# A change to a kernel

A Trainium2 kernel in Tile. Each change is traced through the code before it is run; then its result is given, and at the end why.

## The inputs

From the reference program:

~~~python
kernel_name = 'mk_gps_d1_gnn_r16_367c94'
~~~

The reference program's inputs, by name, type and shape:

~~~text
x: float32 [6250, 256]
src: int32 [100000]
dst: int32 [100000]
edge_weight: float32 [100000]
L0_gnn_W: float32 [256, 256]
L0_gnn_b: float32 [256]
L0_gnn_gamma: float32 [256]
L0_gnn_beta: float32 [256]
L0_mix_Wq: float32 [256, 256]
L0_mix_Wkv: float32 [512, 256]
L0_mix_Wproj: float32 [256, 256]
L0_mix_bproj: float32 [256]
L0_ffn_gate_w: float32 [256, 16]
L0_ffn_gate_b: float32 [16]
L0_ffn_w1: float32 [16, 256, 512]
L0_ffn_b1: float32 [16, 512]
L0_ffn_w2: float32 [16, 512, 256]
L0_ffn_b2: float32 [16, 256]
L0_ffn_gamma: float32 [256]
L0_ffn_beta: float32 [256]
~~~

## The kernel

This version passes the check below. Parts that the changes do not touch are left out, as marked.

~~~python
import heapq
from contextlib import ExitStack
import concourse.bass as bass
import concourse.tile as tile
from concourse import mybir
from concourse._compat import with_exitstack
from concourse.bass import IndirectOffsetOnAxis
from concourse.masks import make_identity
F32 = mybir.dt.float32
BF = mybir.dt.bfloat16
I32 = mybir.dt.int32
I16 = mybir.dt.int16
AF = mybir.ActivationFunctionType
OP = mybir.AluOpType
AX = mybir.AxisListType
P = 128
N = 6250
D = 256
NT = (N + P - 1) // P
NFULL = N // P
GRP = 4
NG = (NT + GRP - 1) // GRP
HEAD = 32
EPS = 1e-5
E_ALL = 100000
EP = 125
EC = E_ALL // EP
BLK = 256
NB = (E_ALL + NT * (BLK - 1)) // BLK
NCOL = NB * BLK // P
DEGC = 8
NE = 16
F = 512
FJ = F // P
KB = (2 * N + NE * (BLK - 1)) // BLK
WROW = 2 * F + FJ * D + FJ + D
def rows(t):
    return min(P, N - t * P)
def bucket(nc, pool, psum, key, n_buckets, n_blocks, pos, blk_of, ones, before):
    v = nc.vector
    p, n = key.shape
    cnt = pool.tile([p, n_buckets], F32, name="cnt")
    one_b = pool.tile([p, n], BF, name="one_b")
    v.memset(one_b, 1.0)
    v.memset(pos, 1.0)
    for t in range(n_buckets):
        hit = pool.tile([p, n], BF, name="hit", bufs=3)
        v.tensor_scalar(hit, key, float(t), None, op0=OP.is_equal, op1=OP.add,
                        accum_out=cnt[:, t:t + 1])
    tot = psum.tile([p, 64], F32, name="tot")
    nc.tensor.matmul(tot[:, :n_buckets], ones[:p, :p], cnt, start=True, stop=True)
    pre = psum.tile([p, 64], F32, name="pre")
    nc.tensor.matmul(pre[:, :n_buckets], before[:p, :p], cnt, start=True, stop=True)
    nblk_i = pool.tile([p, n_buckets], I32, name="nblk_i")
    v.tensor_scalar(nblk_i, tot[:, :n_buckets], float(BLK - 1), None, op0=OP.add)
    v.tensor_scalar(nblk_i, nblk_i, 8, None, op0=OP.logical_shift_right)
    nblk = pool.tile([p, n_buckets], F32, name="nblk")
    v.tensor_copy(nblk, nblk_i)
    first = pool.tile([p, n_buckets], F32, name="first")
    v.tensor_tensor_scan(first, ones[:p, :n_buckets], nblk, 0.0, op0=OP.mult, op1=OP.add)
    v.tensor_sub(first, first, nblk)
    base = pool.tile([p, n_buckets], F32, name="base")
    v.scalar_tensor_tensor(base, first, float(BLK), pre[:, :n_buckets], op0=OP.mult, op1=OP.add)
    for t in range(n_buckets):
        hit = pool.tile([p, n], BF, name="hit", bufs=3)
        v.tensor_scalar(hit, key, float(t), None, op0=OP.is_equal)
        run = pool.tile([p, n], F32, name="run", bufs=2)
        v.tensor_tensor_scan(run, one_b, hit, base[:, t:t + 1], op0=OP.mult, op1=OP.add)
        v.copy_predicated(pos, hit.bitcast(I16), run)
    iota_b = pool.tile([p, n_blocks], F32, name="iota_b")
    nc.gpsimd.iota(iota_b, pattern=[[1, n_blocks]], base=0, channel_multiplier=0,
                   allow_small_or_imprecise_dtypes=True)
    v.memset(blk_of, 0.0)
    for t in range(1, n_buckets):
        v.scalar_tensor_tensor(blk_of, iota_b, first[:, t:t + 1], blk_of, op0=OP.is_ge, op1=OP.add)
CPR = 8
EW = CPR * P
ER = (E_ALL + EW - 1) // EW
NCH = (E_ALL + P - 1) // P
NCA = ER * CPR
PADC = E_ALL - (ER - 1) * EW
NWIN = NCH // CPR + 2
HI = P // 16
HB = 168
LAG = 6
def group_of(c):
    return (c + CPR // 2) // CPR
def load_rows(eng, t, a):
    n = (ER - 2) * EW
    eng.dma_start(t[:ER - 2, :], a[:n].rearrange("(p c) -> p c", p=ER - 2))
    eng.dma_start(t[ER - 2:ER - 1, :], a[n:n + EW].rearrange("(p c) -> p c", p=1))
    eng.dma_start(t[ER - 1:ER, :PADC], a[n + EW:].rearrange("(p c) -> p c", p=1))
class Weave:
    def __init__(self):
        self.steps, self.count = [], 0
    def add(self, at, piece):
        heapq.heappush(self.steps, (at, self.count, piece))
        self.count += 1
    def run(self, slot):
        while self.steps and self.steps[0][0] <= slot:
            at, n, piece = heapq.heappop(self.steps)
            wait = next(piece, None)
            if wait is not None:
                heapq.heappush(self.steps, (slot + wait, n, piece))
@with_exitstack
def gps_layer(ctx: ExitStack, tc: tile.TileContext, x, src, dst, ew, **rest):
    nc = tc.nc
    v = nc.vector
    top = ctx.enter_context(tc.tile_pool(name="top", bufs=1))
    X = top.tile([P, NT, D], F32, name="X")
    rows3 = top.tile([P, 3, EW], F32, name="rows3")
    loc_e, src_e, ew_e = rows3[:ER, 0, :], rows3[:ER, 1, :].bitcast(I32), rows3[:ER, 2, :]
    flag = top.tile([1, 1], I32, name="flag")
    with tc.tile_pool(name="chk", bufs=1) as cp, \
            tc.tile_pool(name="chk_ps", bufs=1, space=bass.MemoryType.PSUM) as cps:
        dst_e = cp.tile([ER, EW], I32, name="dst_e")
        v.memset(dst_e[:, PADC:], N - 50)
        v.memset(ew_e[:, PADC:], 0.0)
        v.memset(src_e[:, PADC:], 0)
        load_rows(nc.sync, dst_e, dst)
        load_rows(nc.scalar, ew_e, ew)
        load_rows(nc.scalar, src_e, src)
        for t0 in range(0, NFULL, 8):
            nc.sync.dma_start(X[:, t0:t0 + 8, :],
                              x[t0 * P:(t0 + 8) * P, :].rearrange("(t p) c -> p t c", p=P))
        nc.sync.dma_start(X[:rows(NFULL), NFULL, :], x[NFULL * P:, :])
        lo = cp.tile([ER, CPR], F32, name="lo")
        nc.gpsimd.iota(lo, pattern=[[P // 2, 2], [0, CPR // 2]], base=-(P // 2), channel_multiplier=P // 2,
                       allow_small_or_imprecise_dtypes=True)
        v.tensor_tensor(loc_e.rearrange("p (j e) -> p j e", j=CPR),
                        dst_e.rearrange("p (j e) -> p j e", j=CPR),
                        lo[:, :, None].to_broadcast([ER, CPR, P]), op=OP.subtract)
        ends = cp.tile([ER, 2], F32, name="ends")
        v.tensor_reduce(ends[:, 0:1], loc_e, axis=AX.X, op=OP.max)
        v.tensor_reduce(ends[:, 1:2], loc_e, axis=AX.X, op=OP.min)
        outside = cp.tile([ER, 2], F32, name="outside")
        v.tensor_scalar(outside[:, 0:1], ends[:, 0:1], float(P), None, op0=OP.is_ge)
        v.tensor_scalar(outside[:, 1:2], ends[:, 1:2], 0.0, None, op0=OP.is_lt)
        one = cp.tile([ER, 1], F32, name="one")
        v.memset(one, 1.0)
        n_out = cps.tile([1, 2], F32, name="n_out")
        nc.tensor.matmul(n_out, one, outside, start=True, stop=True)
        tot = cp.tile([1, 1], F32, name="tot")
        v.tensor_reduce(tot, n_out, axis=AX.X, op=OP.add)
        v.tensor_scalar(flag, tot, 0.0, None, op0=OP.is_equal)
    ok = nc.values_load(flag[0:1, 0:1], min_val=0, max_val=1,
                        skip_runtime_bounds_check_because="a comparison's result")
    with tc.If(ok) as cmp:
        with tc.manual_schedule(engines={mybir.EngineType.PE, mybir.EngineType.DVE, mybir.EngineType.Activation,
                                         mybir.EngineType.SP}):
            windowed_layer(tc, X, rows3, **rest)
    with cmp.Else():
        general_layer(tc, X, src, dst, ew, **rest)
@with_exitstack
def windowed_layer(ctx: ExitStack, tc: tile.TileContext, X, rows3, W, b, gamma, beta, wqT, wkvT, wprojT, bproj,
                   gate_w, gate_b, experts, f_gamma, f_beta, out):
    nc = tc.nc
    v = nc.vector
    act = nc.scalar.activation
    loc_e, src_e, ew_e = rows3[:ER, 0, :], rows3[:ER, 1, :].bitcast(I32), rows3[:ER, 2, :]
    def bcast(ap, n):
        return bass.AP(tensor=ap.tensor, offset=ap.offset, ap=[[0, P], [1, n]])
    keep = ctx.enter_context(tc.tile_pool(name="w_keep", bufs=1))
    dram = ctx.enter_context(tc.tile_pool(name="w_dram", bufs=1, space=bass.MemoryType.DRAM))
    hs = dram.tile([N, D], F32, name="w_hs")
    xslots = dram.tile([KB * BLK, D], F32, name="w_xslots")
    yslots = dram.tile([KB * BLK, D], F32, name="w_yslots")
    def one(shape, name, dt=F32):
        return keep.tile(shape, dt, name=name)
    ident = one([P, P], "ident")
    make_identity(nc, ident)
    iota_row = one([P, P], "iota_row")
    nc.gpsimd.iota(iota_row, pattern=[[1, P]], base=0, channel_multiplier=0,
                   allow_small_or_imprecise_dtypes=True)
    iota_g = one([P, 2, P], "iota_g")
    nc.gpsimd.iota(iota_g[:, 0, :], pattern=[[-P // 2, 2], [1, P // 2]], base=P // 2, channel_multiplier=0,
                   allow_small_or_imprecise_dtypes=True)
    nc.gpsimd.iota(iota_g[:, 1, :], pattern=[[1, P]], base=0, channel_multiplier=0,
                   allow_small_or_imprecise_dtypes=True)
    iota_p = one([P, 1], "iota_p")
    nc.gpsimd.iota(iota_p, pattern=[[0, 1]], base=0, channel_multiplier=1,
                   allow_small_or_imprecise_dtypes=True)
    zero_b = one([P, 512], "zero_b", BF)
    v.memset(zero_b, 0.0)
    ones = one([P, P], "ones")
    v.memset(ones, 1.0)
    eps_t = one([P, 1], "eps_t")
    v.memset(eps_t, EPS)
    dinv = one([P, NT], "dinv")
    rsd = one([P, NT], "rsd")
    nmr = one([P, NT], "nmr")
    mv1 = one([P, NT, 2], "mv1")
    v.memset(mv1, 1.0)
    rs1 = one([P, NT], "rs1")
    nm1 = one([P, NT], "nm1")
    mv2 = one([P, NT, 2], "mv2")
    v.memset(mv2, 1.0)
    rs2 = one([P, NT], "rs2")
    nm2 = one([P, NT], "nm2")
    logits = one([P, NT, NE], "logits")
    w12 = one([P, NT, 2], "w12")
    slot_i = one([P, NT, 2], "slot_i", I32)
    wrow_i = one([P, KB], "wrow_i", I32)
    last = one([P, 2, D], "last")
    loc_t = one([P, NCA], "loc_t")
    w_t = one([P, NCA], "w_t")
    src_t = one([P, NCA], "src_t", I32)
    def stats(pool, mv, src_tile):
        r = src_tile.shape[0]
        st = pool.tile([P, 6], F32, name="bnst", bufs=4)
        v.bn_stats(st[:r], src_tile)
        v.bn_aggr(mv, st[:r])
    def inv_std(pool, rs, var):
        sd = pool.tile([P, rs.shape[1]], F32, name="sd", bufs=2)
        p = rs.shape[0]
        act(sd[:p], var, AF.Sqrt, bias=eps_t[:p], scale=1.0)
        v.reciprocal(rs, sd[:p])
    def minus_mean(nm, mv, rs):
        v.scalar_tensor_tensor(nm, mv[:, :, 0], -1.0, rs, op0=OP.mult, op1=OP.mult)
    with tc.tile_pool(name="deg", bufs=1) as sp, \
            tc.tile_pool(name="deg_ps", bufs=1, space=bass.MemoryType.PSUM) as sps:
        loc_i = sp.tile([P, NCA], I16, name="loc_i")
        def columns(rows_e, outs):
            for h in range(2):
                tp = sps.tile([P, CPR // 2, ER], F32, name="tpe", bufs=2)
                for j in range(CPR // 2):
                    c0 = (h * CPR // 2 + j) * P
                    nc.tensor.transpose(tp[:, j, :], rows_e[:, c0:c0 + P], ident[:ER, :ER])
                for o, copy in outs:
                    copy(o.rearrange("e (p j) -> e j p", j=CPR)[:, h * CPR // 2:(h + 1) * CPR // 2, :], tp)
        columns(loc_e, [(loc_i, v.tensor_copy), (loc_t, nc.scalar.copy)])
        columns(ew_e, [(w_t, nc.scalar.copy)])
        lo_i = sp.tile([P, NCA], I16, name="lo_i")
        hi_i = sp.tile([P, NCA], I16, name="hi_i")
        v.tensor_scalar(lo_i, loc_i, 15, None, op0=OP.bitwise_and)
        v.tensor_scalar(hi_i, loc_i, 4, None, op0=OP.logical_shift_right)
        lo_b = sp.tile([P, NCA], BF, name="lo_b")
        hi_b = sp.tile([P, NCA], BF, name="hi_b")
        v.tensor_copy(lo_b, lo_i)
        v.tensor_copy(hi_b, hi_i)
        w3 = sp.tile([P, 3, NCA], BF, name="w3")
        left = sp.tile([P, NCA], F32, name="left")
        v.tensor_copy(w3[:, 0, :], w_t)
        v.tensor_sub(left, w_t, w3[:, 0, :])
        v.tensor_copy(w3[:, 1, :], left)
        v.tensor_sub(left, left, w3[:, 1, :])
        v.tensor_copy(w3[:, 2, :], left)
        deg = sps.tile([16, 3, 512], F32, name="deg")
        for i in range(3):
            nc.tensor.matmul(deg[:, i, :3 * HB], zero_b[:, :16], zero_b[:, :3 * HB], start=True, stop=False)
        C = NCA // 2
        for c0 in range(0, NCA, C):
            lo1 = sp.tile([P, 16, C], BF, name="lo1", bufs=2)
            for i in range(16):
                v.tensor_scalar(lo1[:, i, :], lo_b[:, c0:c0 + C], float(i), None, op0=OP.is_equal)
            hw = sp.tile([P, HI, 3, C], BF, name="hw", bufs=2)
            for i in range(HI):
                for s in range(3):
                    v.scalar_tensor_tensor(hw[:, i, s, :], hi_b[:, c0:c0 + C], float(i), w3[:, s, c0:c0 + C],
                                           op0=OP.is_equal, op1=OP.mult)
            for c in range(c0, min(c0 + C, NCH)):
                g0 = 4 * group_of(c)
                h0 = g0
                while h0 < g0 + HI:
                    i = h0 // HB
                    h1 = min(g0 + HI, (i + 1) * HB)
                    nc.tensor.matmul(deg[:, i, (h0 - i * HB) * 3:(h1 - i * HB) * 3], lo1[:, :, c - c0],
                                     hw[:, h0 - g0:h1 - g0, :, c - c0].rearrange("p h s -> p (h s)"),
                                     start=False, stop=False)
                    h0 = h1
            if c0 == 0:
                sf = sp.tile([ER, EW], F32, name="sf")
                nc.scalar.copy(sf, src_e)
                columns(sf, [(src_t, nc.scalar.copy)])
        for i in range(3):
            nc.tensor.matmul(deg[:, i, :3 * HB], zero_b[:, :16], zero_b[:, :3 * HB], start=False, stop=True)
        for t in range(NT):
            stats(sp, mv1[:rows(t), t, :], X[:rows(t), t, :])
        inv_std(sp, rs1, mv1[:, :, 1])
        minus_mean(nm1, mv1, rs1)
        spread = sp.tile([16, 8, P], F32, name="spread")
        v.memset(spread, 0.0)
        for a in range(8):
            v.tensor_copy(spread[:, a, a * 16:(a + 1) * 16], ident[:16, :16])
        deg16 = sp.tile([16, 3, HB], F32, name="deg16")
        for i in range(3):
            v.tensor_reduce(deg16[:, i, :], deg[:, i, :3 * HB].rearrange("p (h s) -> p h s", s=3),
                            axis=AX.X, op=OP.add)
        dps = sps.tile([P, NT], F32, name="dps")
        d8 = deg16.rearrange("p i h -> p (i h)")[:, 4:4 + 8 * NT].rearrange("p (t a) -> p t a", a=8)
        for a in range(8):
            nc.tensor.matmul(dps, spread[:, a, :], d8[:, :, a], start=(a == 0), stop=(a == 7))
        sdeg = sp.tile([P, NT], F32, name="sdeg")
        act(sdeg, dps, AF.Sqrt, bias=ones[:, 0:1], scale=1.0)
        v.reciprocal(dinv, sdeg)
        v.tensor_mul(rsd, rs1, dinv)
        minus_mean(nmr, mv1, rsd)
    msg = ctx.enter_context(ExitStack())
    sums = msg.enter_context(tc.tile_pool(name="w_sums", bufs=1))
    AGG = sums.tile([P, NT, D], F32, name="AGG")
    TG = 7
    for t0 in range(0, NT, TG):
        for t in range(t0, t0 + TG):
            r = rows(t)
            if t % 5 < 2:
                act(AGG[:r, t, :], X[:r, t, :], AF.Identity, bias=nmr[:r, t:t + 1], scale=rsd[:r, t:t + 1])
            else:
                v.tensor_scalar(AGG[:r, t, :], X[:r, t, :], mv1[:r, t, 0:1], rsd[:r, t:t + 1],
                                op0=OP.subtract, op1=OP.mult)
        n = min(NFULL, t0 + TG) - t0
        nc.sync.dma_start(hs[t0 * P:(t0 + n) * P, :].rearrange("(t p) c -> p t c", p=P), AGG[:, t0:t0 + n, :])
        if n < TG:
            nc.sync.dma_start(hs[NFULL * P:, :], AGG[:rows(NFULL), NFULL, :])
    wp = msg.enter_context(tc.tile_pool(name="w_wts", bufs=1))
    def weight(ap, n, name):
        w = wp.tile([P, 2, n], F32, name=name)
        nc.scalar.dma_start(w, ap.rearrange("(k p) n -> p k n", p=P))
        return w
    wkv_sb = weight(wkvT, 2 * D, "wkv_sb")
    wq_sb = weight(wqT, D, "wq_sb")
    w_sb = weight(W, D, "w_sb")
    wproj_sb = weight(wprojT, D, "wproj_sb")
    gw = weight(gate_w, NE, "gw")
    par = wp.tile([P, 4, D], F32, name="par")
    for i, a in enumerate((b, gamma, beta, bproj)):
        nc.scalar.dma_start(par[:, i, :], bcast(a, D))
    gb = wp.tile([P, NE], F32, name="gb")
    nc.scalar.dma_start(gb, bcast(gate_b, NE))
    nc.scalar.dma_start(last[:, 0, :], bcast(f_gamma, D))
    nc.scalar.dma_start(last[:, 1, :], bcast(f_beta, D))
    mp = msg.enter_context(tc.tile_pool(name="w_msg", bufs=4))
    aps = msg.enter_context(tc.tile_pool(name="acc_ps", bufs=2, space=bass.MemoryType.PSUM))
    ps = msg.enter_context(tc.tile_pool(name="mix_ps", bufs=6, space=bass.MemoryType.PSUM))
    def bank(name):
        return ps.tile([P, 512], F32, name=name, tag="bank")
    def transposes(dst_ps, src_tile):
        r = src_tile.shape[0]
        for k in range(2):
            nc.tensor.transpose(dst_ps[:, k, :r], src_tile[:, k * P:(k + 1) * P], ident[:r, :r])
    v.tensor_scalar(par[:, 1:3, :], par[:, 1:3, :], 0.5, None, op0=OP.mult)
    heads = wp.tile([P, P], F32, name="heads")
    v.memset(heads, 0.0)
    for h in range(P // HEAD):
        v.memset(heads[h * HEAD:(h + 1) * HEAD, h * HEAD:(h + 1) * HEAD], 1.0)
    zero = wp.tile([P, 2 * D], F32, name="zero")
    v.memset(zero, 0.0)
    zero = zero[:, None, :].to_broadcast([P, 4, 2 * D])
    XA = 4
    xa = []
    for i in range(XA):
        xa.append(wp.tile([P, D + 1], F32, name=f"xa{i}"))
        v.memset(xa[i][:, D:], 1.0)
    M = wp.tile([P, 2, D], F32, name="M")
    ksum = wp.tile([P, D], F32, name="ksum")
    kx = []
    def attend(t):
        r = rows(t)
        xn = xa[t % XA]
        act(xn[:r, :D], X[:r, t, :], AF.Identity, bias=nm1[:r, t:t + 1], scale=rs1[:r, t:t + 1])
        yield 1
        tp = bank("tp").rearrange("p (k c) -> p k c", k=4)
        transposes(tp, xn[:r, :D])
        xnT = mp.tile([P, 2, P], F32, name="xnT", bufs=3)
        nc.scalar.copy(xnT[:, :, :r], tp[:, :2, :r])
        yield 2
        kp = bank("kp")
        for k in range(2):
            nc.tensor.matmul(kp[:r, :D], xnT[:, k, :r], wkv_sb[:, k, :D], start=(k == 0), stop=(k == 1))
        e = mp.tile([P, D], F32, name="e", bufs=3)
        v.tensor_scalar(e[:r], kp[:r, :D], 0.0, None, op0=OP.min)
        act(e[:r], e[:r], AF.Exp)
        yield 2
        kf = mp.tile([P, D], F32, name="kf", bufs=3)
        v.scalar_tensor_tensor(kf[:r], kp[:r, :D], 0.0, e[:r], op0=OP.max, op1=OP.add)
        yield 2
        if t == 0:
            kx.extend((bank("kx0"), bank("kx1")))
        for j in range(2):
            nc.tensor.matmul(kx[j][:, :D + 1], kf[:r, j * P:(j + 1) * P], xn[:r], start=(t == 0), stop=(t == NT - 1))
    def context():
        kxs = wp.tile([P, 2, D + 1], F32, name="kxs")
        for j in range(2):
            v.tensor_copy(kxs[:, j, :], kx[j][:, :D + 1])
        yield 2
        kxT = wp.tile([P, 2, D], F32, name="kxT")
        for j in range(2):
            tp = bank("tp").rearrange("p (k c) -> p k c", k=4)
            transposes(tp, kxs[:, j, :D])
            nc.scalar.copy(kxT[:, :, j * P:(j + 1) * P], tp[:, :2, :])
        diag = wp.tile([P, 2, P], F32, name="diag")
        for j in range(2):
            v.tensor_scalar(diag[:, j, :], ident, kxs[:, j, D:D + 1], None, op0=OP.mult)
        yield 3
        kp = bank("kp")
        for j in range(2):
            nc.tensor.matmul(kp[:, j * P:(j + 1) * P], ones, diag[:, j, :], start=True, stop=True)
        v.tensor_copy(ksum, kp[:, :D])
        cT = bank("cT")
        for j in range(2):
            for k in range(2):
                nc.tensor.matmul(cT[:, j * P:(j + 1) * P], wkv_sb[:, k, D + j * P:D + (j + 1) * P],
                                 kxT[:, k, j * P:(j + 1) * P], start=(k == 0), stop=(k == 1))
        cbd = wp.tile([P, 2, P], F32, name="cbd")
# ... lines 404 to 410 left out
    def residual(ts_):
        n = len(ts_)
        R = [rows(t) for t in ts_]
        mv = mp.tile([P, n, 2], F32, name="mv", bufs=2)
        rs = mp.tile([P, n], F32, name="rs", bufs=2)
        v.memset(mv, 1.0)
        xn, xgT, qh, e, q, h, qT = [], [], [], [], [], [], []
        for i, t in enumerate(ts_):
            r = R[i]
            xn.append(mp.tile([P, D], F32, name="xn", bufs=4))
            act(xn[i][:r], X[:r, t, :], AF.Identity, bias=nm1[:r, t:t + 1], scale=rs1[:r, t:t + 1])
            yield 1
        for i, t in enumerate(ts_):
# ... lines 424 to 427 left out
            xgT.append(mp.tile([P, 4, P], F32, name="xgT", bufs=4))
            nc.scalar.copy(xgT[i][:, :, :r], tp[:, :, :r])
            yield 1
        for i, t in enumerate(ts_):
# ... lines 432 to 437 left out
            e.append(mp.tile([P, D], F32, name="e", bufs=3))
            v.tensor_scalar(e[i][:r], qh[i][:r, :D], 0.0, None, op0=OP.min)
            act(e[i][:r], e[i][:r], AF.Exp)
            h.append(mp.tile([P, D], F32, name="h", bufs=4))
# ... lines 442 to 445 left out
            q.append(mp.tile([P, D], F32, name="q", bufs=3))
            v.scalar_tensor_tensor(q[i][:r], qh[i][:r, :D], 0.0, e[i][:r], op0=OP.max, op1=OP.add)
            qk = mp.tile([P, D], F32, name="qk", bufs=2)
            v.tensor_mul(qk[:r], q[i][:r], ksum[:r])
            den = mp.tile([P, 8], F32, name="den", bufs=2)
# ... lines 451 to 458 left out
            qT.append(mp.tile([P, 2, P], F32, name="qT", bufs=4))
# ... lines 460 to 481 left out
        for i, t in enumerate(ts_):
            r = R[i]
            y = mp.tile([P, D], F32, name="y2", bufs=2)
# ... lines 485 to 487 left out
            yT = mp.tile([P, 2, P], F32, name="yT", bufs=2)
# ... lines 489 to 491 left out
            for k in range(2):
                nc.tensor.matmul(gl[:r, :NE], yT[:, k, :r], gw[:, k, :], start=(k == 0), stop=(k == 1))
            v.tensor_add(logits[:r, t, :], gl[:r, :NE], gb[:r])
    weave = Weave()
    pitch = 3.5
# ... lines 497 to 507 left out
    NROW = 3 * EW // D
    hrows, hots, accs = {}, {}, {}
    slot = 0
    while slot < NCH + LAG or weave.steps:
        c = slot
        if c < NCH:
# ... lines 514 to 517 left out
            hots[c] = mp.tile([P, P], F32, name="hot", bufs=LAG + 4)
# ... lines 519 to 521 left out
        if 0 <= c < NCH:
# ... lines 523 to 525 left out
            if first:
                accs[g] = aps.tile([P, D], F32, name="acc")
# ... lines 528 to 542 left out
    before = one([P, P], "before")
    v.tensor_scalar(before, iota_row, iota_p, None, op0=OP.is_gt)
    with tc.tile_pool(name="w_gate", bufs=1) as gp, \
            tc.tile_pool(name="w_gate_ps", bufs=1, space=bass.MemoryType.PSUM) as gps:
        full = [P, NT, NE]
        ie = iota_row[:, None, :NE].to_broadcast(full)
        key = gp.tile([P, NT, 2], F32, name="key")
        top = gp.tile([P, NT, 2], F32, name="top")
        hit = gp.tile(full, F32, name="top_hit")
        for k in range(2):
            v.tensor_reduce(top[:, :, k], logits, axis=AX.X, op=OP.max)
            v.tensor_tensor(hit, logits, top[:, :, k:k + 1].to_broadcast(full), op=OP.is_lt)
            v.scalar_tensor_tensor(hit, hit, float(NE), ie, op0=OP.mult, op1=OP.add)
            v.tensor_reduce(key[:, :, k], hit, axis=AX.X, op=OP.min)
            if k == 0:
                v.tensor_tensor(hit, ie, key[:, :, 0:1].to_broadcast(full), op=OP.is_equal)
                v.scalar_tensor_tensor(logits, hit, -3.0e38, logits, op0=OP.mult, op1=OP.add)
        v.tensor_sub(w12[:, :, 1], top[:, :, 1], top[:, :, 0])
        ex = gp.tile([P, NT], F32, name="ex")
        act(ex, w12[:, :, 1], AF.Exp)
        tok = gp.tile([P, NT], F32, name="tok")
        nc.gpsimd.iota(tok, pattern=[[P, NT]], base=0, channel_multiplier=1,
                       allow_small_or_imprecise_dtypes=True)
        v.tensor_scalar(tok, tok, float(N), 64.0, op0=OP.is_ge, op1=OP.mult)
        keyb = gp.tile([P, 2 * NT], BF, name="keyb")
        v.tensor_tensor(keyb.rearrange("p (t k) -> p t k", k=2), key,
                        tok[:, :, None].to_broadcast([P, NT, 2]), op=OP.add)
        pos = gp.tile([P, 2 * NT], F32, name="kpos")
        blk_of = gp.tile([P, KB], F32, name="kblk")
# ... lines 572 to 574 left out
        for t in range(NT):
            r = rows(t)
            y = gp.tile([P, D], F32, name="y3", bufs=8)
# ... lines 578 to 585 left out
        den = gp.tile([P, NT], F32, name="den2")
# ... lines 587 to 589 left out
    with tc.tile_pool(name="w_ffn", bufs=2) as fp, \
            tc.tile_pool(name="w_ffn_ps", bufs=2, space=bass.MemoryType.PSUM) as ps:
        offs, wts, xss, xTs = [], {}, {}, {}
        def fetch(k):
            if k % 8 == 0:
                _, offs[:] = nc.values_load_multi_w_load_instructions(
                    wrow_i[0:1, k:k + 8], engines=[mybir.EngineType.SP], min_val=0,
                    max_val=(NE - 1) * P,
                    skip_runtime_bounds_check_because="a block's expert is 0 to NE - 1 by its count")
            wts[k] = fp.tile([P, WROW], F32, name="wt", bufs=4)
            nc.sync.dma_start(wts[k], experts[bass.ds(offs[k % 8], P), :])
            xss[k] = fp.tile([P, 2, D], F32, name="xs", bufs=4)
            nc.sync.dma_start(xss[k], xslots[k * BLK:(k + 1) * BLK, :].rearrange("(u p) c -> p u c", p=P))
        def turn(k):
            xs = xss.pop(k)
            tp = ps.tile([P, 2, BLK], F32, name="tp")
            for u in range(2):
                for c in range(2):
                    nc.tensor.transpose(tp[:, c, u * P:(u + 1) * P], xs[:, u, c * P:(c + 1) * P], ident)
            xTs[k] = fp.tile([P, 2, BLK], F32, name="xT")
            v.tensor_copy(xTs[k], tp)
# ... lines 611 to 613 left out
        for k in range(KB):
# ... lines 615 to 621 left out
            hT = fp.tile([P, FJ, BLK], F32, name="hT")
            for j in range(FJ):
                hp = ps.tile([P, BLK], F32, name="hp", bufs=3)
# ... lines 625 to 630 left out
            y = fp.tile([P, 2, D], F32, name="y")
            for u in range(2):
                yp = ps.tile([P, D], F32, name="yp")
# ... lines 634 to 638 left out
    with tc.tile_pool(name="w_fin", bufs=3) as fp:
        RG = 7
        parts, ys = {}, {}
        def collect(t):
            r = rows(t)
            for k in range(2):
                parts[t, k] = fp.tile([P, D], F32, name="part", bufs=16)
                nc.gpsimd.indirect_dma_start(
                    out=parts[t, k][:r], out_offset=None, in_=yslots,
                    in_offset=IndirectOffsetOnAxis(ap=slot_i[:r, t, k:k + 1], axis=0))
        for t in range(7):
            collect(t)
        for t0 in range(0, NT, RG):
            mv = fp.tile([P, RG, 2], F32, name="mv", bufs=2)
            rs = fp.tile([P, RG], F32, name="rs", bufs=2)
            v.memset(mv, 1.0)
            for t in range(t0, t0 + RG):
                r = rows(t)
                y = ys[t] = fp.tile([P, D], F32, name="y4", bufs=2 * RG)
# ... lines 658 to 667 left out
            for t in range(t0, t0 + RG):
# ... lines 669 to 671 left out
                o = fp.tile([P, D], F32, name="o", bufs=4)
# ... lines 673 to 675 left out
def general_layer(ctx: ExitStack, tc: tile.TileContext, X, src, dst, ew, W, b, gamma, beta, wqT, wkvT,
# ... lines 677 to 679 left out
    def bcast(ap, n):
        return bass.AP(tensor=ap.tensor, offset=ap.offset, ap=[[0, P], [1, n]])
    keep = ctx.enter_context(tc.tile_pool(name="keep", bufs=1))
    dram = ctx.enter_context(tc.tile_pool(name="dram", bufs=1, space=bass.MemoryType.DRAM))
    hs = dram.tile([N, D], F32, name="hs")
    slots = dram.tile([P * NCOL, 3], I32, name="slots")
    xslots = dram.tile([KB * BLK, D], F32, name="xslots")
    yslots = dram.tile([KB * BLK, D], F32, name="yslots")
    ident = keep.tile([P, P], F32, name="ident")
    make_identity(nc, ident)
    iota_row = keep.tile([P, P], F32, name="iota_row")
    nc.gpsimd.iota(iota_row, pattern=[[1, P]], base=0, channel_multiplier=0,
                   allow_small_or_imprecise_dtypes=True)
    iota_p = keep.tile([P, 1], F32, name="iota_p")
    nc.gpsimd.iota(iota_p, pattern=[[0, 1]], base=0, channel_multiplier=1,
                   allow_small_or_imprecise_dtypes=True)
    ones = keep.tile([P, P], F32, name="ones")
    v.memset(ones, 1.0)
    before = keep.tile([P, P], F32, name="before")
    v.tensor_scalar(before, iota_row, iota_p, None, op0=OP.is_gt)
    eps_t = keep.tile([P, 1], F32, name="eps_t")
    v.memset(eps_t, EPS)
    heads = keep.tile([P, P], F32, name="heads")
# ... lines 703 to 705 left out
    dinv = keep.tile([P, NT], F32, name="dinv")
    tile_off = keep.tile([P, NB], I32, name="tile_off")
    mv1 = keep.tile([P, NT, 2], F32, name="mv1")
    v.memset(mv1, 1.0)
    rs1 = keep.tile([P, NT], F32, name="rs1")
    logits = keep.tile([P, NT, NE], F32, name="logits")
    v.memset(logits, 0.0)
    w12 = keep.tile([P, NT, 2], F32, name="w12")
    slot_i = keep.tile([P, NT, 2], I32, name="slot_i")
    wrow_i = keep.tile([P, KB], I32, name="wrow_i")
    last = keep.tile([P, 2, D], F32, name="last")
    AGG = keep.tile([P, NT, D], F32, name="AGG")
    v.memset(AGG[:, NFULL, :], 0.0)
    def stats(pool, mv, src_tile):
        r = src_tile.shape[0]
        st = pool.tile([P, 6], F32, name="bnst", bufs=4)
        v.bn_stats(st[:r], src_tile)
        v.bn_aggr(mv, st[:r])
    def inv_std(pool, rs, var):
        sd = pool.tile([P, rs.shape[1]], F32, name="sd", bufs=2)
        p = rs.shape[0]
        nc.scalar.activation(sd[:p], var, AF.Sqrt, bias=eps_t[:p], scale=1.0)
        v.reciprocal(rs, sd[:p])
    def normalise(dst_tile, src_tile, mv, rs):
        v.tensor_scalar(dst_tile, src_tile, mv[:, 0:1], rs, op0=OP.subtract, op1=OP.mult)
    edge = ctx.enter_context(ExitStack())
    epool = edge.enter_context(tc.tile_pool(name="edge", bufs=1, side="right"))
    pack = epool.tile([EP, EC, 3], I32, name="pack")
    packf = pack.bitcast(F32)
    addr = epool.tile([EP, EC], I32, name="addr")
    with tc.tile_pool(name="sort", bufs=1) as sp, \
            tc.tile_pool(name="sort_ps", bufs=1, space=bass.MemoryType.PSUM) as sps:
        dst_i = sp.tile([EP, EC], I32, name="dst_i")
        src_i = sp.tile([EP, EC], I32, name="src_i")
        ew_t = sp.tile([EP, EC], F32, name="ew_t")
# ... lines 741 to 743 left out
        empty = sp.tile([P, NCOL * 3], I32, name="empty")
# ... lines 745 to 751 left out
        tid_i = sp.tile([EP, EC], I32, name="tid_i")
        v.tensor_scalar(tid_i, dst_i, 7, None, op0=OP.logical_shift_right)
        tid = sp.tile([EP, EC], BF, name="tid")
        v.tensor_copy(tid, tid_i)
        loc_i = sp.tile([EP, EC], I32, name="loc_i")
# ... lines 757 to 760 left out
        pos = sp.tile([EP, EC], F32, name="pos")
        blk_of = sp.tile([EP, NB], F32, name="blk_of")
        bucket(nc, sp, sps, tid, NT, NB, pos, blk_of, ones, before)
        v.tensor_scalar(tile_off[:EP], blk_of, float(D), None, op0=OP.mult)
        pos_i = sp.tile([EP, EC], I32, name="pos_i")
# ... lines 766 to 776 left out
        deg = sps.tile([P, 64], F32, name="deg")
        for c0 in range(0, EC, DEGC):
            loc = sp.tile([EP, DEGC, P], F32, name="loc", bufs=2)
            v.tensor_tensor(loc, packf[:, c0:c0 + DEGC, 1:2].to_broadcast([EP, DEGC, P]),
                            iota_row[:EP, None, :].to_broadcast([EP, DEGC, P]), op=OP.is_equal)
            wt = sp.tile([EP, DEGC, NT], F32, name="wt", bufs=2)
# ... lines 783 to 789 left out
        sdeg = sp.tile([P, NT], F32, name="sdeg")
# ... lines 791 to 796 left out
    apool = attn.enter_context(tc.tile_pool(name="attn", bufs=1))
    qT = apool.tile([P, 2, N], F32, name="qT")
    with tc.tile_pool(name="proj", bufs=2) as wp, \
            tc.tile_pool(name="proj_ps", bufs=2, space=bass.MemoryType.PSUM) as ps, \
            tc.tile_pool(name="ctx_ps", bufs=1, space=bass.MemoryType.PSUM) as cps:
        def weight(ap, n, name):
            w = wp.tile([P, 2, n], F32, name=name, bufs=1)
            nc.scalar.dma_start(w, ap.rearrange("(k p) n -> p k n", p=P))
            return w
# ... lines 806 to 809 left out
        for i in range(2):
            va = wp.tile([P, 2, P + 1], F32, name=f"vaug{i}", bufs=1)
            v.memset(va[:, :, P:], 1.0)
            vaug.append(va)
        ctx_ps = [cps.tile([P, 512], F32, name=f"ctx{j}") for j in range(2)]
        def elu1(dst_tile, src_ps, shape, name):
            r, n = src_ps.shape
            e = wp.tile(shape, F32, name=name, bufs=1)
            v.tensor_scalar(e[:r, :n], src_ps, 0.0, None, op0=OP.min)
            nc.scalar.activation(e[:r, :n], e[:r, :n], AF.Exp)
            v.scalar_tensor_tensor(dst_tile, src_ps, 0.0, e[:r, :n], op0=OP.max, op1=OP.add)
        for g in range(NG):
            t0, t1 = g * GRP, min(NT, (g + 1) * GRP)
            n = min(N, t1 * P) - t0 * P
            xnT = wp.tile([P, 2, GRP * P], F32, name="xnT", bufs=1)
            for t in range(t0, t1):
                r, o = rows(t), (t - t0) * P
                xn = wp.tile([P, D], F32, name="xn", bufs=3)
                normalise(xn[:r], X[:r, t, :], mv1[:r, t, :], rs1[:r, t:t + 1])
                tp = ps.tile([P, 2, P], F32, name="tp")
# ... lines 830 to 832 left out
                kv = ps.tile([P, 2 * D], F32, name="kv")
# ... lines 834 to 838 left out
                kf = wp.tile([P, D], F32, name="kf")
                elu1(kf[:r], kv[:r, :D], [P, D], "ke")
                hp = ps.tile([P, 512], F32, name="qh")
# ... lines 842 to 848 left out
            for j in range(2):
                qp = ps.tile([P, 512], F32, name="qh")
# ... lines 851 to 860 left out
        ctx_bd = wp.tile([P, 2, P], F32, name="ctx_bd", bufs=1)
        sum_bd = wp.tile([P, 2, P], F32, name="sum_bd", bufs=1)
# ... lines 863 to 865 left out
        for g in range(NG):
            n0, n1 = g * 512, min(N, (g + 1) * 512)
            n = n1 - n0
            for j in range(2):
                num = ps.tile([P, 512], F32, name="kv")
                nc.tensor.matmul(num[:, :n], ctx_bd[:, j, :], qT[:, j, n0:n1], start=True, stop=True)
                den = ps.tile([P, 512], F32, name="qh")
                nc.tensor.matmul(den[:, :n], sum_bd[:, j, :], qT[:, j, n0:n1], start=True, stop=True)
                inv = wp.tile([P, 512], F32, name="qe", bufs=1)
# ... lines 875 to 878 left out
    with tc.tile_pool(name="msg", bufs=4) as mp, \
            tc.tile_pool(name="msg_ps", bufs=4, space=bass.MemoryType.PSUM) as ps:
        es = mp.tile([P, NCOL, 3], I32, name="es", bufs=1)
# ... lines 882 to 885 left out
        for k in range(NB):
# ... lines 887 to 892 left out
            part = ps.tile([P, D], F32, name="part")
            for u in range(2):
                c = 2 * k + u
                hrow = mp.tile([P, D], F32, name="hrow", bufs=8)
# ... lines 897 to 899 left out
                hot = mp.tile([P, P], F32, name="hot")
# ... lines 901 to 905 left out
    with tc.tile_pool(name="res", bufs=3) as ep, \
            tc.tile_pool(name="res_ps", bufs=2, space=bass.MemoryType.PSUM) as ps:
        par = ep.tile([P, 4, D], F32, name="par", bufs=1)
        for i, a in enumerate((b, gamma, beta, bproj)):
            nc.scalar.dma_start(par[:, i, :], bcast(a, D))
        gb = ep.tile([P, NE], F32, name="gb", bufs=1)
        nc.scalar.dma_start(gb, bcast(gate_b, NE))
        wproj_sb = ep.tile([P, 2, D], F32, name="wproj_sb", bufs=1)
        nc.scalar.dma_start(wproj_sb, wprojT.rearrange("(k p) n -> p k n", p=P))
        gw = ep.tile([P, 2, NE], F32, name="gw", bufs=1)
        nc.scalar.dma_start(gw, gate_w.rearrange("(k p) n -> p k n", p=P))
        RG = 7
        for t0 in range(0, NT, RG):
            ts_ = range(t0, t0 + RG)
            mv = ep.tile([P, RG, 2], F32, name="mv", bufs=2)
            rs = ep.tile([P, RG], F32, name="rs", bufs=2)
# ... lines 922 to 929 left out
            mv2 = ep.tile([P, RG, 2], F32, name="mv2", bufs=2)
            rs2 = ep.tile([P, RG], F32, name="rs2", bufs=2)
            v.memset(mv2, 1.0)
            for t in ts_:
# ... lines 934 to 938 left out
                xn = ep.tile([P, D], F32, name="xn")
# ... lines 940 to 942 left out
                mix = ps.tile([P, D], F32, name="mix")
# ... lines 944 to 946 left out
                m = ep.tile([P, D], F32, name="m")
# ... lines 948 to 953 left out
            for t in ts_:
                r, i = rows(t), t - t0
                normalise(AGG[:r, t, :], X[:r, t, :], mv2[:r, i, :], rs2[:r, i:i + 1])
                tp = ps.tile([P, 2, P], F32, name="tp")
                for k in range(2):
                    nc.tensor.transpose(tp[:, k, :r], AGG[:r, t, k * P:(k + 1) * P], ident[:r, :r])
                yT = ep.tile([P, 2, P], F32, name="yT")
                nc.scalar.copy(yT[:, :, :r], tp[:, :, :r])
                gl = ps.tile([P, NE], F32, name="gl")
                for k in range(2):
                    nc.tensor.matmul(gl[:r], yT[:, k, :r], gw[:, k, :], start=(k == 0), stop=(k == 1))
                v.tensor_add(logits[:r, t, :], gl[:r], gb[:r])
    attn.close()
    with tc.tile_pool(name="gate", bufs=1) as gp, \
            tc.tile_pool(name="gate_ps", bufs=1, space=bass.MemoryType.PSUM) as gps:
        full = [P, NT, NE]
        ie = iota_row[:, None, :NE].to_broadcast(full)
        key = gp.tile([P, NT, 2], F32, name="key")
        top = gp.tile([P, NT, 2], F32, name="top")
        hit = gp.tile(full, F32, name="top_hit")
        for k in range(2):
            v.tensor_reduce(top[:, :, k], logits, axis=AX.X, op=OP.max)
            v.tensor_tensor(hit, logits, top[:, :, k:k + 1].to_broadcast(full), op=OP.is_lt)
            v.scalar_tensor_tensor(hit, hit, float(NE), ie, op0=OP.mult, op1=OP.add)
            v.tensor_reduce(key[:, :, k], hit, axis=AX.X, op=OP.min)
            if k == 0:
                v.tensor_tensor(hit, ie, key[:, :, 0:1].to_broadcast(full), op=OP.is_equal)
                v.scalar_tensor_tensor(logits, hit, -3.0e38, logits, op0=OP.mult, op1=OP.add)
        v.tensor_sub(w12[:, :, 1], top[:, :, 1], top[:, :, 0])
        ex = gp.tile([P, NT], F32, name="ex")
        nc.scalar.activation(ex, w12[:, :, 1], AF.Exp)
        den = gp.tile([P, NT], F32, name="den")
# ... lines 986 to 988 left out
        tok = gp.tile([P, NT], F32, name="tok")
        nc.gpsimd.iota(tok, pattern=[[P, NT]], base=0, channel_multiplier=1,
                       allow_small_or_imprecise_dtypes=True)
        v.tensor_scalar(tok, tok, float(N), 64.0, op0=OP.is_ge, op1=OP.mult)
        keyb = gp.tile([P, 2 * NT], BF, name="keyb")
        v.tensor_tensor(keyb.rearrange("p (t k) -> p t k", k=2), key,
                        tok[:, :, None].to_broadcast([P, NT, 2]), op=OP.add)
        pos = gp.tile([P, 2 * NT], F32, name="kpos")
        blk_of = gp.tile([P, KB], F32, name="kblk")
# ... lines 998 to 1008 left out
    with tc.tile_pool(name="ffn", bufs=2) as fp, \
            tc.tile_pool(name="ffn_ps", bufs=2, space=bass.MemoryType.PSUM) as ps:
        for k in range(KB):
            wt = fp.tile([P, WROW], F32, name="wt", bufs=3)
# ... lines 1013 to 1019 left out
            xs = fp.tile([P, 2, D], F32, name="xs", bufs=3)
            nc.sync.dma_start(xs, xslots[k * BLK:(k + 1) * BLK, :].rearrange("(u p) c -> p u c", p=P))
            tp = ps.tile([P, 2, BLK], F32, name="tp")
# ... lines 1023 to 1025 left out
            xT = fp.tile([P, 2, BLK], F32, name="xT")
            v.tensor_copy(xT, tp)
            hT = fp.tile([P, FJ, BLK], F32, name="hT")
            for j in range(FJ):
                hp = ps.tile([P, BLK], F32, name="hp")
# ... lines 1031 to 1034 left out
            y = fp.tile([P, 2, D], F32, name="y")
            for u in range(2):
                yp = ps.tile([P, D], F32, name="yp")
# ... lines 1038 to 1042 left out
    with tc.tile_pool(name="fin", bufs=3) as fp:
        RG = 7
        for t0 in range(0, NT, RG):
            mv = fp.tile([P, RG, 2], F32, name="mv", bufs=2)
            rs = fp.tile([P, RG], F32, name="rs", bufs=2)
            v.memset(mv, 1.0)
            for t in range(t0, t0 + RG):
                r = rows(t)
                y = AGG[:r, t, :]
                for k in range(2):
                    part = fp.tile([P, D], F32, name="part", bufs=6)
# ... lines 1054 to 1059 left out
            for t in range(t0, t0 + RG):
# ... lines 1061 to 1065 left out
                o = fp.tile([P, D], F32, name="o")
                v.tensor_add(o[:r], y, X[:r, t, :])
                nc.sync.dma_start(out[t * P:t * P + r, :], o[:r])
def kernel(**inputs):
# ... lines 1070 to 1090 left out
    for name, val in given.items():
        val = np.ascontiguousarray(val)
        arrays[f"in_{name}"] = val
        args[name] = nc.dram_tensor(f"in_{name}", val.shape, mybir.dt.from_np(val.dtype),
                                    kind="ExternalInput").ap()
    args["out"] = nc.dram_tensor("out_dram", (N, D), F32, kind="ExternalOutput").ap()
# ... lines 1097 to 1101 left out
~~~

## The check

Each version is built for the chip and then run in the instruction-level simulator with its race detector on. The run must end, and the outputs must be finite and agree with the reference within bounds. A version can fail by a data race, a semaphore race, a deadlock, NaN or inf, wrong values, a read of memory that it has not written, or a refusal by the build. The simulator fills memory that was never written with NaN and refuses most reads of bytes that still belong to an earlier tile. Tile gives a tile its slot at its first write; tiles of one tag take their slots in the order in which the code first writes them, while other ready work may be reordered; a deadlock over slots is found when the kernel is built. The race detector takes semaphore waits and drains, with what follows from them, as order. Queue order serves between TensorE's matmuls and transposes, except in the row-tile case below; on another engine it does not order a compute instruction's write after an earlier compute instruction's read, whatever the distance. It also counts as data races, when nothing orders them, two engines on one PSUM bank and 32-partition quadrant, reads included; two matmuls from different row tiles of one tiling mode into one bank and quadrant; and two Pool instructions in which different Q7 cores both read or both write the same 16 partitions, the cores being counted from each operand's start partition. A wait on an engine's compute instruction covers its earlier compute instructions. Most reads of SBUF or PSUM bytes last written under another tensor's name are refused, padding included.

## Change 1, to the kernel above

~~~diff
--- before.py
+++ after.py
@@ -114,7 +114,7 @@
     with tc.tile_pool(name="chk", bufs=1) as cp, \
             tc.tile_pool(name="chk_ps", bufs=1, space=bass.MemoryType.PSUM) as cps:
         dst_e = cp.tile([ER, EW], I32, name="dst_e")
-        v.memset(dst_e[:, PADC:], N - 50)
+        v.memset(dst_e[:, PADC:], N - 1)
         v.memset(ew_e[:, PADC:], 0.0)
         v.memset(src_e[:, PADC:], 0)
         load_rows(nc.sync, dst_e, dst)
~~~

### Trace

1. The diff has one hunk. The fill value of `v.memset(dst_e[:, PADC:], ...)` goes from N - 50 = 6200 to N - 1 = 6249. It touches `dst_e` (pool "chk", I32, [ER, EW]) and through it `loc_e`, `ends`, `outside` and `flag`. No shape, engine, tag, PSUM bank or semaphore changes.

2. Constants: EW = 1024, ER = ceil(100000/1024) = 98, PADC = 100000 - 97·1024 = 672, NCH = 782, NCA = 784, NT = 49, NFULL = 48, rows(48) = 106.

3. Which filled bytes survive? `load_rows` writes rows 0..95 whole, row 96 whole, and `t[ER - 1:ER, :PADC]`. Only row 97, columns 672..1023, keeps the fill. The instruction, its access pattern and its write-after-write relation to the DMAs are unchanged, so Tile's dependencies are the same. 6249 is exact in int32 and fp32.

4. The window base. `lo` comes from an iota with `pattern=[[64, 2], [0, 4]]`, base -64 and channel_multiplier 64. So lo[p, j] = 64p - 64 for j < 4 and 64p for j ≥ 4. Cross-check: chunk c = 8p + j has group_of(c) = p for j < 4 and p + 1 for j ≥ 4, so lo = 64(g - 1), which agrees. For row 97, j ≥ 4, lo = 6208.

5. The padded columns fall in j = 5 (columns 672..767), j = 6 and j = 7, all with lo = 6208.
- New value: loc = 6249 - 6208 = 41, inside [0, 128).
- Old value: loc = 6200 - 6208 = -8.

6. That -8 disagrees with the apparent purpose of the constant, so it is rechecked. `outside[:, 1:2]` is `ends[:, 1:2] is_lt 0.0`, and the minimum of row 97 is at most -8, so it is 1. Then `n_out` sums to at least 1, `tot` is nonzero and `flag` is 0. Could the iota pattern be read innermost first? Then lo would alternate, 6144 for even j and 6208 for odd j, and j = 5 and j = 7 still give -8. Either way the passing version always takes `cmp.Else()` and runs `general_layer`. Its pass covers execution of the general path only.

7. After the change the padding no longer forces `flag` to 0, and the branch depends on `dst`. The windowed path needs every edge of chunk c inside [64(g-1), 64(g-1)+128). At 16 edges per node, 1024 edges cover 64 nodes. A dst-sorted list with near-constant degree fits, with a slack of about 32 nodes each side. An unsorted list does not fit. The body of `setup_inputs` is not printed; the name contains "r16".

8. Case A: some real edge lies outside its window. `flag` is 0 and `general_layer` runs. It takes `X, src, dst, ew` from DRAM and X, and not `rows3`, so the result is identical to the passing version.

9. Case B: all edges fit and `windowed_layer` executes for the first time. The build of both branches is unchanged, so refusal and slot deadlock are closed. The padding edges have w = 0 (`memset(ew_e[:, PADC:], 0.0)`) and src = 0. For loc 41, `lo_i` = 9 and `hi_i` = 2 < HI = 8. The `hw` entries are 0·1 = 0, so `deg` gains nothing.

10. Range of `deg`: c = 781 gives g = 98, g0 = 392 and h up to 400 < 3·HB = 504. `d8` reads columns 4..395. Each `deg[:, i, :504]` is first zeroed by a `start=True` matmul in its own bank. The later `start=False` writes add onto set bits, as the Trainium skill page "PSUM — Partial Sum Buffer" describes. This closes.

11. Unwritten reads in the windowed path. `one([P, NT, NE], "logits")` has no printed memset, whereas `general_layer` has `v.memset(logits, 0.0)`. The printed writer is `v.tensor_add(logits[:r, t, :], ...)`, and for t = 48 it covers rows 0..105. The gate reads all of it: `v.tensor_reduce(top[:, :, k], logits, ...)`. On the printed lines, partitions 106..127 of tile 48 are never written, so that read would meet NaN or an earlier tile's bytes from "chk". Lines 497–507 and 528–542 are left out and precede the gate, so whether they fill it is not shown.

12. Remaining places. `mv1` and `mv2` are memset to 1.0 before the partial writes. `AGG[:, t0:t0 + n, :]` stores only full tiles, and the tail stores 106 rows. The `zero` tile points to a `xslots` fill in lines that are left out. `context`, `residual` and `kernel` are partly left out.

13. Weighing. The altered instruction itself is safe (steps 3, 5, 9). The real effect is that the fast path is unlocked. The constants fit sorted edges closely (64 nodes per 1024 edges, 16 per node), which favours case B. In case B the first printed fault is the full read of `logits` over rows that no printed line writes. In case A the version passes unchanged. The forecast is a read of unwritten or stale memory at the gate's first `tensor_reduce`, with a pass as the runner-up.

Verdict before the run: it reads memory that it has not written, or goes out of bounds (chance of passing: 42 in 100).

### Result

The version read memory that it had not written, or went out of bounds.

~~~text
RuntimeError: Attempt to read data for sbuf tensor logits_152 (id: 31) accessed memory that's partially uninitialized
~~~

## Trying a fix

Step 11 found this fault: `logits_152` is the windowed `logits`, and its partially uninitialized bytes are partitions 106 to 127 of tile 48. A repair can give them finite values before the gate; a fill at the allocation, as in `general_layer`, keeps the new padding value.

~~~diff
--- before.py
+++ after.py
@@ -199,4 +199,5 @@
     nm2 = one([P, NT], "nm2")
     logits = one([P, NT, NE], "logits")
+    v.memset(logits, 0.0)
     w12 = one([P, NT, 2], "w12")
     slot_i = one([P, NT, 2], "slot_i", I32)
~~~

The fill defines every byte before the partial `v.tensor_add` writes, on the same engine, with Tile tracking the overlap. Zero logits stay finite in the gate, and `tok` adds 64 to the padding keys, so they match no bucket from 0 to 15. No new tile or space is needed. The remaining risk is a second fault in the windowed path, which only now runs to its end, partly through left-out lines. Chance of passing: 87 in 100.

The patched version passed the check.

The run confirms that no refused read remains on the simulated path; the patched version was not run on a chip. The patch cures the unwritten read and gives up nothing of the change. It also fills tiles 0 to 47, which the printed `v.tensor_add` covers. The forecast's "match no bucket from 0 to 15" guesses that the left-out `bucket` call takes `NE` buckets.

## Why change 1 failed

The check's rule decides: a VectorE instruction's read of memory never written, such as the gate's first `tensor_reduce` makes, is refused. Before the change, the padding forced `flag` to 0, so the windowed gate never ran.

Likely only the checker objects (chip not run). `key` comes from a comparison and `ie`, so it lies in 0..31 whatever the bytes hold; `tok` adds 64, past all 16 experts. `collect` uses `slot_i[:r]`. `bucket`'s call, the lines that write `xslots` and `w12`'s later readers are not printed. If they too leave the padding rows out, the fill changes no output on a chip: it only gives defined values to bytes that the gate reads and whose results go unused.

The trace in hindsight. Step 11 decided it, building on steps 5 and 6, which showed that the old -8 forced `general_layer`; these three hold.

Steps 7 and 13 rested on a guess about the unprinted `setup_inputs`; the message settles case B, with all edges inside their windows. Step 11 left open whether left-out lines fill `logits` and whether the bytes were unwritten or stale. The message reports them uninitialized, so nothing before the read filled them all. Step 12 guessed an `xslots` fill from the `zero` tile; those lines remain unprinted. The patched version's pass shows that the simulator met no further fault in the windowed path.

To carry over. When a constant feeds a runtime branch flag, recompute the flag before and after, since the change may run a branch that the earlier pass never executed. In that branch, compare each tile written as `[:r]` on the tail tile with its full-tile readers and look for a write that fills the remaining rows, such as the memset in the sibling branch here.
